# LoRA kernel: fifth PSUM bank for building the A table, regrouped loads and stores with some stores on the Activation queue, and a reworked last-two-duo tail that adds x on the tensor engine

A Trainium2 kernel in raw Bass, reviewed for correctness before it was run.

## The reference

~~~python
import numpy as np
import jax
import jax.numpy as jnp
def _softmax(x, axis=-1):
    return jax.nn.softmax(x, axis=axis)
def _gelu(x):
    return jax.nn.gelu(x, approximate=True)
def _silu(x):
    return jax.nn.silu(x)
def _sigmoid(x):
    return jax.nn.sigmoid(x)
def _layernorm(x, axis=-1, eps=1e-05):
    m = jnp.mean(x, axis=axis, keepdims=True)
    v = jnp.var(x, axis=axis, keepdims=True)
    return (x - m) / jnp.sqrt(v + eps)
def _scatter_add(tgt, idx, src, axis=0):
    return tgt.at[idx].add(src)
def _segment_sum(src, seg, n):
    return jax.ops.segment_sum(src, seg, n)
kernel_name = 'mk_cond_resid_d1_seqx_r4_3d6235'
def setup_inputs(seed: int=0):
    np.random.seed(seed)
    _w = jnp.asarray
    def _rec_inputs():
        import jax
        import jax.numpy as jnp
        _rk = jax.random.key(seed)
        x = -0.000125 + 0.9999 * jax.random.normal(jax.random.fold_in(_rk, 1), (64, 64, 1024), jnp.float32)
        _lenS = 64 - jax.random.randint(jax.random.fold_in(_rk, 7), (64,), 0, max(1, 64 // 4) + 1, jnp.int32)
        _lenS2 = 64 - jax.random.randint(jax.random.fold_in(_rk, 8), (64,), 0, max(1, 64 // 4) + 1, jnp.int32)
        itok_B_3_7 = jax.random.randint(jax.random.fold_in(_rk, 11), (64,), 3, 8, jnp.int32)
        return (x, itok_B_3_7)
    x, itok_B_3_7 = _rec_inputs()
    def _L0_cond_setup():
        import jax, jax.numpy as jnp
        import numpy as np
        RANK = 16
        ALPHA = 16.0
        SCALING = ALPHA / RANK
        N_ADAPTERS = 8
        IN_F = 1024
        OUT_F = 1024
        BATCH = 4
        SEQ = 512
        key = jax.random.key(seed)
        kx, ka, kb, ki = jax.random.split(key, 4)
        x = jax.random.normal(kx, (BATCH, SEQ, IN_F), dtype=jnp.float32)
        A = jax.random.normal(ka, (N_ADAPTERS, OUT_F, RANK), dtype=jnp.float32) * 0.02
        B = jax.random.normal(kb, (N_ADAPTERS, RANK, IN_F), dtype=jnp.float32) * 0.02
        adapter_ids = jax.random.randint(ki, (BATCH,), 0, N_ADAPTERS, dtype=jnp.int32)
        return {'x': x, 'A': A, 'B': B, 'adapter_ids': adapter_ids}
    _L0_cond_all = _L0_cond_setup()
    _L0_cond_in = {k: v for k, v in _L0_cond_all.items() if k in ('A', 'B')}
    del _L0_cond_all
    return {'x': x, 'itok_B_3_7': itok_B_3_7, 'L0_cond_A': _L0_cond_in['A'], 'L0_cond_B': _L0_cond_in['B']}
def reference(x, itok_B_3_7, L0_cond_A, L0_cond_B):
    import jax
    import jax.numpy as jnp
    def _L0_cond_ref(x, A, B, adapter_ids):
        import jax, jax.numpy as jnp
        import numpy as np
        RANK = 16
        ALPHA = 16.0
        SCALING = ALPHA / RANK
        N_ADAPTERS = 8
        IN_F = 1024
        OUT_F = 1024
        BATCH = 4
        SEQ = 512
        B_sel = B[adapter_ids]
        A_sel = A[adapter_ids]
        Bx = jnp.einsum('bni,bri->bnr', x, B_sel)
        out = jnp.einsum('bnr,bor->bno', Bx, A_sel)
        return out * SCALING
    x = x + _L0_cond_ref(x, L0_cond_A, L0_cond_B, itok_B_3_7)
    return x
_drawn_inputs = setup_inputs
def setup_inputs(seed=0):
    import zlib
    import numpy as np
    out = dict(_drawn_inputs(seed))
    spreads = {}
    factors = {}
    for name, (base, spread) in spreads.items():
        noise = np.random.default_rng([zlib.crc32(name.encode()), seed]).standard_normal(out[name].shape)
        drawn = base * np.exp(spread * noise) if base else spread * noise
        out[name] = jnp.asarray(drawn.astype(out[name].dtype))
    for name, factor in factors.items():
        out[name] = (out[name] * factor).astype(out[name].dtype)
    return out
~~~

## The kernel before

This version passed the check below.

~~~python
from contextlib import ExitStack
import numpy as np
import concourse.bass as bass
from concourse import mybir
def lora_kernel(nc: bass.Bass, x: bass.AP, ids: bass.AP, a_in: bass.AP, b_in: bass.AP, out: bass.AP):
    F32, F32R, I32 = mybir.dt.float32, mybir.dt.float32r, mybir.dt.int32
    ALU = mybir.AluOpType
    SEQS, SEQ, D = x.shape
    ADAPTERS, RANK, _ = b_in.shape
    P = 128
    CHUNKS = D // P
    PER_TILE = P // SEQ
    DUO_SEQS = 2 * PER_TILE
    DUOS = SEQS // DUO_SEQS
    TILES = 2 * DUOS
    BANK = 512
    HALF = CHUNKS // 2
    HALVES = D // BANK
    J = BANK // P
    QUAD = 2 * RANK
    K_UP = 4 * RANK
    UNITS = 4
    B_UNITS = 2
    A_BANKS = 4
    A_BY_ACT = (1, 3, 5)
    A_BY_DVE = (0, 2, 4, 6, 7)
    B_HOME, A_HOME, PARTS_HOME, TURNED_HOME = TILES - 1, TILES - 2, TILES - 4, TILES - 6
    B_OWN = CHUNKS * RANK
    WARM_UPS = 21
    SQUARE = 2 * RANK
    PAIRS = ADAPTERS // 2
    PER_ROW = BANK // SQUARE
    SPLITS = 2
    PER_SPLIT = PAIRS // SPLITS
    rows = x.rearrange("s t d -> (s t) d").rearrange("(n p) d -> p n d", p=P)
    out_rows = out.rearrange("s t d -> (s t) d").rearrange("(n p) d -> p n d", p=P)
    LOADS = [(t, t + 1) for t in range(6)] + [(t, t + 2) for t in range(6, 12, 2)]
    LOADS += [(t, t + 4) for t in range(12, 24, 4)] + [(24, 26), (26, 30), (30, 32)]
    STORES = ([(t, t + 4) for t in range(0, 12, 4)] + [(t, t + 2) for t in range(12, 24, 2)]
              + [(t, t + 1) for t in range(24, TILES)])
    LOAD_OF = {tile: n for n, (first, end) in enumerate(LOADS) for tile in range(first, end)}
    ctx = ExitStack()
    with ctx:
        def sb(name, shape, dt=F32):
            return ctx.enter_context(nc.sbuf_tensor(name, shape, dt))
        def pb(name, shape):
            return ctx.enter_context(nc.psum_tensor(name, shape, F32))
        def sem(name):
            return ctx.enter_context(nc.semaphore(name))
        x_all = sb("x_all", [P, TILES, D])
        id_row = sb("id_row", [1, SEQS], I32)
        b_table = sb("b_table", [P, ADAPTERS * B_OWN])
        a_table = sb("a_table", [P, ADAPTERS * BANK], F32R)
        ident = sb("ident", [P, P])
        twice = sb("twice", [P, P], F32R)
        x_t = [sb(f"x_t{i}", [P, CHUNKS, 2, P]) for i in range(2)]
        b_duo = [sb(f"b_duo{i}", [P, DUO_SEQS, CHUNKS, QUAD]) for i in range(2)]
        bx_parts = [sb(f"bx_parts{i}", [P, DUO_SEQS, P], F32R) for i in range(2)]
        a_duo = [sb(f"a_duo{i}", [P, DUO_SEQS, BANK], F32R) for i in range(2)]
        b_nat = x_all[:, B_HOME, :]
        a_nat = x_all[:, A_HOME, :]
        a_parts = x_all[:, PARTS_HOME:A_HOME, :].rearrange("p n d -> p (n d)")
        a_turned = x_all[:, TURNED_HOME:PARTS_HOME, :].rearrange("p n d -> p (n d)")
        a_rounded = a_duo[1]
        t_bank = [pb(f"t_bank{i}", [P, BANK]) for i in range(2)]
        bx_bank = [pb(f"bx_bank{i}", [P, BANK]) for i in range(2)]
        y_banks = [pb(f"y_banks{i}", [P, D]) for i in range(2)]
        ids_loaded = sem("ids_loaded")
        a_loaded = sem("a_loaded")
        b_loaded = sem("b_loaded")
        x_loaded = [sem(f"x_loaded{n}") for n in range(len(LOADS))]
        stored = sem("stored")
        ident_steps = sem("ident_steps")
        parts_zeroed = sem("parts_zeroed")
        twice_zeroed = sem("twice_zeroed")
        twice_filled = sem("twice_filled")
        a_high_done = sem("a_high_done")
        a_rest_done = sem("a_rest_done")
        a_turned_done = sem("a_turned_done")
        a_rounded_done = sem("a_rounded_done")
        t_filled = sem("t_filled")
        t_copied = sem("t_copied")
        a_filled = sem("a_filled")
        a_copied_act = sem("a_copied_act")
        a_copied_dve = sem("a_copied_dve")
        a_gathered = sem("a_gathered")
        b_gathered = sem("b_gathered")
        bx_done = sem("bx_done")
        high_done = sem("high_done")
        rest_done = sem("rest_done")
        parts_done = sem("parts_done")
        y_filled = sem("y_filled")
        y_drained = sem("y_drained")
        block = ctx.enter_context(nc.Block())
        def a_bank(a):
            half = a % A_BANKS // 2
            return y_banks[a % 2][:, half * BANK:(half + 1) * BANK]
        def a_raw(split):
            size = PER_SPLIT * PER_ROW * RANK
            return a_nat[:, split * size:(split + 1) * size].rearrange("p (l r) -> p l r", r=RANK)
        def a_part(split, part):
            size = PER_SPLIT * BANK
            return (a_parts[:, split * size:(split + 1) * size]
                    .rearrange("p (l t r) -> p l t r", t=2, r=RANK)[:, :, part, :])
        def a_columns(a):
            return a_table[:, a * BANK:(a + 1) * BANK].rearrange("k (i m) -> k m i", i=SQUARE)
        def a_filled_columns(a):
            return a_bank(a).rearrange("k (m i) -> k m i", i=SQUARE)
        def own_tokens(duo, first_row, end_row):
            blocks = (bx_parts[duo % 2][first_row:end_row, :, :]
                      .rearrange("k (t s) (b n) -> k t (s b) n", t=2, b=PER_TILE))
            return blocks[:, :, 0::PER_TILE + 1, :]
        @block.sync
        def _(sp):
            sp.dma_start(a_nat.rearrange("p (j w) -> p j w", j=PAIRS),
                         a_in.rearrange("a (b m) r -> (a b) (m r)", m=PER_ROW).rearrange("(j p) w -> p j w", j=PAIRS)
                         ).then_inc(a_loaded, 16)
            for n, (first, end) in enumerate(LOADS):
                if end > TURNED_HOME:
                    sp.wait_ge(t_filled, B_UNITS)
                    sp.wait_ge(a_rounded_done, PAIRS)
                sp.dma_start(x_all[:, first:end, :], rows[:, first:end, :]).then_inc(x_loaded[n], 16)
            for first, end in STORES:
                sp.wait_ge(y_drained, end)
                sp.dma_start(out_rows[:, first:end, :], x_all[:, first:end, :]).then_inc(stored, 16)
            sp.wait_ge(stored, 16 * len(STORES))
        @block.gpsimd
        def _(pool):
            nc.gpsimd.memset(ident[:, :], 0.0).then_inc(ident_steps, 1)
            pool.wait_ge(ident_steps, 1)
            nc.gpsimd.affine_select(out=ident[:, :], in_=ident[:, :], compare_op=ALU.not_equal, fill=1.0,
                                    base=0, pattern=[[-1, P]], channel_multiplier=1).then_inc(ident_steps, 1)
            for i in range(2):
                nc.gpsimd.memset(bx_parts[i][:, :, :].bitcast(F32), 0.0).then_inc(parts_zeroed, 1)
            nc.gpsimd.memset(twice[:, :].bitcast(F32), 0.0).then_inc(twice_zeroed, 1)
            pool.wait_ge(ids_loaded, 16)
            def adapters_of(duo):
                return nc.values_load_multi_w_load_instructions(
                    id_row[0:1, duo * DUO_SEQS:(duo + 1) * DUO_SEQS], engines=[pool.engine],
                    min_val=0, max_val=ADAPTERS - 1,
                    skip_runtime_bounds_check_because="the ids are indices of the adapters")[1]
            def round_a(j):
                pool.wait_ge(a_turned_done, j + 1)
                nc.gpsimd.tensor_copy(a_rounded[:, j, :], a_turned[:, j * BANK:(j + 1) * BANK]
                                      ).then_inc(a_rounded_done, 1)
            def gather_b(duo, adapters):
                if duo >= 2:
                    pool.wait_ge(bx_done, duo - 1)
                for k in range(DUO_SEQS):
                    last = nc.gpsimd.tensor_copy(b_duo[duo % 2][:, k, :, :].rearrange("p c (e r) -> p c e r", e=2),
                                                 b_table[:, bass.ds(adapters[k] * B_OWN, B_OWN)]
                                                 .rearrange("p (c r) -> p c r", c=CHUNKS).unsqueeze(2)
                                                 .to_broadcast([P, CHUNKS, 2, RANK]))
                last.then_inc(b_gathered, 1)
            def gather_a(duo, adapters):
                if duo >= 2:
                    pool.wait_ge(y_filled, 2 * (duo - 1))
                for k in range(DUO_SEQS):
                    last = nc.gpsimd.tensor_copy(a_duo[duo % 2][:, k, :],
                                                 a_table[:, bass.ds(adapters[k] * BANK, BANK)])
                last.then_inc(a_gathered, 1)
            here = adapters_of(0)
            for j in range(PAIRS):
                round_a(j)
                if j == PAIRS // 2 - 1:
                    pool.wait_ge(t_copied, B_UNITS)
                    gather_b(0, here)
            for duo in range(DUOS):
                if duo + 1 < DUOS:
                    after = adapters_of(duo + 1)
                    gather_b(duo + 1, after)
                if duo == 0:
                    pool.wait_ge(a_copied_act, len(A_BY_ACT))
                    pool.wait_ge(a_copied_dve, len(A_BY_DVE))
                gather_a(duo, here)
                here = after
        @block.tensor
        def _(pe):
            pe.wait_ge(ident_steps, 2)
            for _ in range(WARM_UPS):
                nc.tensor.transpose(t_bank[0][:, 0:P], ident[:, :], ident[:, :])
            pe.wait_ge(b_loaded, 16)
            for unit in range(B_UNITS):
                for c in range(HALF):
                    last = nc.tensor.transpose(bx_bank[unit][:, c * P:(c + 1) * P],
                                               b_nat[:, (unit * HALF + c) * P:(unit * HALF + c + 1) * P], ident[:, :])
                last.then_inc(t_filled, 1)
            def a_pair(j):
                pe.wait_ge(a_rounded_done, j + 1)
                if j == 0:
                    pe.wait_ge(twice_filled, PAIRS)
                for e in range(2):
                    before = 2 * j + e - A_BANKS
                    if before in A_BY_ACT:
                        pe.wait_ge(a_copied_act, A_BY_ACT.index(before) + 1)
                    if before in A_BY_DVE:
                        pe.wait_ge(a_copied_dve, A_BY_DVE.index(before) + 1)
                    half = slice(e * K_UP, (e + 1) * K_UP)
                    last = nc.tensor.matmul(a_bank(2 * j + e), twice[half, :], a_rounded[half, j, :],
                                            start=True, stop=True)
                last.then_inc(a_filled, 1)
            def transpose_unit(duo, unit):
                tile, half = unit // 2, unit % 2
                load = LOAD_OF[2 * duo + tile]
                if unit == 0 or half == 0 and load > LOAD_OF[2 * duo]:
                    pe.wait_ge(x_loaded[load], 16)
                if duo or unit >= 2:
                    pe.wait_ge(t_copied, B_UNITS + UNITS * duo + unit - 1)
                for c in range(HALF):
                    at = (half * HALF + c) * P
                    last = nc.tensor.transpose(t_bank[unit % 2][:, c * P:(c + 1) * P],
                                               x_all[:, 2 * duo + tile, at:at + P], ident[:, :])
                last.then_inc(t_filled, 1)
            def down(duo, first, end):
                if first == 0:
                    pe.wait_ge(b_gathered, duo + 1)
                pe.wait_ge(t_copied, B_UNITS + UNITS * duo + (3 if end <= HALF else 4))
                for c in range(first, end):
                    for k in range(DUO_SEQS):
                        tile, s = k // PER_TILE, k % PER_TILE
                        last = nc.tensor.matmul(bx_bank[duo % 2][k * QUAD:(k + 1) * QUAD, 0:SEQ],
                                                b_duo[duo % 2][:, k, c, :],
                                                x_t[duo % 2][:, c, tile, s * SEQ:(s + 1) * SEQ],
                                                start=(c == 0), stop=(c == CHUNKS - 1))
                if end == CHUNKS:
                    last.then_inc(bx_done, 1)
            def up(duo):
                pe.wait_ge(a_gathered, duo + 1)
                pe.wait_ge(parts_done, duo + 1)
                for tile in range(2):
                    if duo == 0:
                        pe.wait_ge(a_copied_act, len(A_BY_ACT))
                        pe.wait_ge(a_copied_dve, len(A_BY_DVE))
                    else:
                        pe.wait_ge(y_drained, 2 * (duo - 1) + tile + 1)
                    for s in range(PER_TILE):
                        for h in range(HALVES):
                            ranks = slice(h * K_UP, (h + 1) * K_UP)
                            k = tile * PER_TILE + s
                            last = nc.tensor.matmul(y_banks[tile][:, h * BANK:(h + 1) * BANK],
                                                    bx_parts[duo % 2][ranks, k, :], a_duo[duo % 2][ranks, k, :],
                                                    start=(s == 0), stop=(s == PER_TILE - 1))
                    last.then_inc(y_filled, 1)
            transpose_unit(0, 0)
            transpose_unit(0, 1)
            transpose_unit(0, 2)
            transpose_unit(0, 3)
            a_pair(0)
            a_pair(1)
            for duo in range(DUOS):
                if duo + 1 < DUOS:
                    transpose_unit(duo + 1, 0)
                    transpose_unit(duo + 1, 1)
                down(duo, 0, HALF)
                if duo == 0:
                    a_pair(2)
                if duo + 1 < DUOS:
                    transpose_unit(duo + 1, 2)
                    transpose_unit(duo + 1, 3)
                if duo == 0:
                    a_pair(3)
                down(duo, HALF, CHUNKS)
                if duo:
                    up(duo - 1)
            up(DUOS - 1)
        @block.scalar
        def _(act):
            act.dma_start(b_nat, b_in.rearrange("a r i -> (a r) i")).then_inc(b_loaded, 16)
            act.dma_start(id_row[:, :], ids.rearrange("(o s) -> o s", o=1)).then_inc(ids_loaded, 16)
            def double_parts(duo):
                act.wait_ge(rest_done, duo + 1)
                nc.scalar.copy(own_tokens(duo, K_UP, 2 * K_UP),
                               own_tokens(duo, 0, K_UP)).then_inc(parts_done, 1)
            act.wait_ge(a_loaded, 16)
            for split in range(SPLITS):
                nc.scalar.copy(a_part(split, 0).bitcast(F32R), a_raw(split)).then_inc(a_high_done, 1)
            for unit in range(B_UNITS):
                act.wait_ge(t_filled, unit + 1)
                nc.scalar.copy(
                    b_table[:, :].rearrange("p (a c r) -> p c a r", a=ADAPTERS, c=CHUNKS)
                    [:, unit * HALF:(unit + 1) * HALF],
                    bx_bank[unit][:, :].rearrange("p (c a r) -> p c a r", c=HALF, a=ADAPTERS)).then_inc(t_copied, 1)
            def copy_x(duo, unit):
                tile, half = unit // 2, unit % 2
                act.wait_ge(t_filled, B_UNITS + UNITS * duo + unit + 1)
                nc.scalar.copy(x_t[duo % 2][:, half * HALF:(half + 1) * HALF, tile, :],
                               t_bank[unit % 2][:, :].rearrange("p (c n) -> p c n", c=HALF)).then_inc(t_copied, 1)
            def copy_a(a):
                act.wait_ge(a_filled, a // 2 + 1)
                nc.scalar.copy(a_columns(a), a_filled_columns(a)).then_inc(a_copied_act, 1)
            def split_high(duo):
                act.wait_ge(bx_done, duo + 1)
                if duo < 2:
                    act.wait_ge(parts_zeroed, duo + 1)
                else:
                    act.wait_ge(y_filled, 2 * (duo - 1))
                for k in range(DUO_SEQS):
                    s = k % PER_TILE
                    last = nc.scalar.copy(bx_parts[duo % 2][0:QUAD, k, s * SEQ:(s + 1) * SEQ],
                                          bx_bank[duo % 2][k * QUAD:(k + 1) * QUAD, 0:SEQ])
                last.then_inc(high_done, 1)
            for unit in range(UNITS):
                copy_x(0, unit)
            copy_a(A_BY_ACT[0])
            for duo in range(DUOS):
                if duo + 1 < DUOS:
                    copy_x(duo + 1, 0)
                    copy_x(duo + 1, 1)
                if duo == 0:
                    copy_a(A_BY_ACT[1])
                if duo:
                    double_parts(duo - 1)
                if duo + 1 < DUOS:
                    copy_x(duo + 1, 2)
                    copy_x(duo + 1, 3)
                if duo == 0:
                    copy_a(A_BY_ACT[2])
                split_high(duo)
            double_parts(DUOS - 1)
        @block.vector
        def _(dve):
            for half in range(HALVES):
                dve.wait_ge(twice_zeroed, 1)
                dve.wait_ge(ident_steps, 2)
                for e in range(2):
                    quad = slice((2 * e + half) * SQUARE, (2 * e + half + 1) * SQUARE)
                    nc.vector.tensor_copy(twice[quad, half * K_UP:(half + 1) * K_UP].rearrange("p (e k) -> p e k", e=2),
                                          ident[quad, quad].unsqueeze(1).to_broadcast([SQUARE, 2, SQUARE])
                                          ).then_inc(twice_filled, 1)
            for split in range(SPLITS):
                dve.wait_ge(a_high_done, split + 1)
                nc.vector.tensor_tensor(a_part(split, 1).bitcast(F32R), a_raw(split), a_part(split, 0),
                                        ALU.subtract).then_inc(a_rest_done, 1)
                dve.wait_ge(a_rest_done, split + 1)
                for j in range(split * PER_SPLIT, (split + 1) * PER_SPLIT):
                    columns = slice(j * BANK, (j + 1) * BANK)
                    nc.vector.transpose(a_turned[:, columns], a_parts[:, columns]).then_inc(a_turned_done, 1)
            for a in A_BY_DVE:
                dve.wait_ge(a_filled, a // 2 + 1)
                nc.vector.tensor_copy(a_columns(a), a_filled_columns(a)).then_inc(a_copied_dve, 1)
            def split_rest(duo):
                dve.wait_ge(high_done, duo + 1)
                for k in range(DUO_SEQS):
                    s = k % PER_TILE
                    cols = slice(s * SEQ, (s + 1) * SEQ)
                    last = nc.vector.tensor_tensor(bx_parts[duo % 2][QUAD:K_UP, k, cols],
                                                   bx_bank[duo % 2][k * QUAD:(k + 1) * QUAD, 0:SEQ],
                                                   bx_parts[duo % 2][0:QUAD, k, cols], ALU.subtract)
                last.then_inc(rest_done, 1)
            def add_x(duo, tile):
                dve.wait_ge(y_filled, 2 * duo + tile + 1)
                here = x_all[:, 2 * duo + tile, :]
                product = y_banks[tile][:, :]
                nc.vector.tensor_tensor(here, product, here, ALU.add).then_inc(y_drained, 1)
            split_rest(0)
            for duo in range(1, DUOS):
                add_x(duo - 1, 0)
                split_rest(duo)
                add_x(duo - 1, 1)
            add_x(DUOS - 1, 0)
            add_x(DUOS - 1, 1)
def kernel(x, itok_B_3_7, L0_cond_A, L0_cond_B):
    import concourse.bacc as bacc
    from concourse.bass_utils import run_bass_kernel_spmd
    nc = bacc.Bacc("TRN2", target_bir_lowering=False, num_devices=1)
    arrays, args = {}, []
    for name, a in (("x", x), ("ids", itok_B_3_7), ("A", L0_cond_A), ("B", L0_cond_B)):
        a = np.ascontiguousarray(a)
        arrays[f"in_{name}"] = a
        args.append(nc.dram_tensor(f"in_{name}", a.shape, mybir.dt.from_np(a.dtype), kind="ExternalInput").ap())
    out = nc.dram_tensor("out_y", x.shape, mybir.dt.float32, kind="ExternalOutput").ap()
    lora_kernel(nc, *args, out)
    return run_bass_kernel_spmd(nc, [arrays], core_ids=[0]).results[0]["out_y"]
~~~

## The change

The change shortens the start and the end of the kernel. At the start, a fifth PSUM bank, borrowed from `bx_bank[1]`, lets the A-table matmuls run earlier, and the first three stores move to the Activation queue. At the end, tile 29 and half of tile 31 are summed in PSUM: an identity matmul puts x there, the LoRA products accumulate on top, and ScalarE copies the sum out. VectorE then has less work after the last matmul, and the tail is spread over three engines.

~~~diff
--- before.py
+++ after.py
@@ -20,9 +20,10 @@
     QUAD = 2 * RANK
     K_UP = 4 * RANK
     UNITS = 4
     B_UNITS = 2
-    A_BANKS = 4
+    A_BANKS = 5
+    A_BANK_OF = (0, 1, 2, 3, 4, 0, 1, 2)
     A_BY_ACT = (1, 3, 5)
     A_BY_DVE = (0, 2, 4, 6, 7)
     B_HOME, A_HOME, PARTS_HOME, TURNED_HOME = TILES - 1, TILES - 2, TILES - 4, TILES - 6
     B_OWN = CHUNKS * RANK
@@ -33,12 +34,12 @@
     SPLITS = 2
     PER_SPLIT = PAIRS // SPLITS
     rows = x.rearrange("s t d -> (s t) d").rearrange("(n p) d -> p n d", p=P)
     out_rows = out.rearrange("s t d -> (s t) d").rearrange("(n p) d -> p n d", p=P)
-    LOADS = [(t, t + 1) for t in range(6)] + [(t, t + 2) for t in range(6, 12, 2)]
-    LOADS += [(t, t + 4) for t in range(12, 24, 4)] + [(24, 26), (26, 30), (30, 32)]
-    STORES = ([(t, t + 4) for t in range(0, 12, 4)] + [(t, t + 2) for t in range(12, 24, 2)]
-              + [(t, t + 1) for t in range(24, TILES)])
+    LOADS = [(t, t + 1) for t in range(4)] + [(t, t + 2) for t in range(4, 10, 2)]
+    LOADS += [(t, t + 4) for t in range(10, 30, 4)] + [(30, 32)]
+    STORES_BY_ACT = {5: (0, 4), 7: (4, 8), 9: (8, 12)}
+    STORES = [(12, 16)] + [(t, t + 2) for t in range(16, 24, 2)] + [(t, t + 1) for t in range(24, TILES)]
     LOAD_OF = {tile: n for n, (first, end) in enumerate(LOADS) for tile in range(first, end)}
     ctx = ExitStack()
     with ctx:
         def sb(name, shape, dt=F32):
@@ -90,23 +91,27 @@
         rest_done = sem("rest_done")
         parts_done = sem("parts_done")
         y_filled = sem("y_filled")
         y_drained = sem("y_drained")
+        sum_filled = sem("sum_filled")
+        sum_copied = sem("sum_copied")
         block = ctx.enter_context(nc.Block())
         def a_bank(a):
-            half = a % A_BANKS // 2
-            return y_banks[a % 2][:, half * BANK:(half + 1) * BANK]
+            n = A_BANK_OF[a]
+            if n == A_BANKS - 1:
+                return bx_bank[1][:, :]
+            return y_banks[n % 2][:, n // 2 * BANK:(n // 2 + 1) * BANK]
         def a_raw(split):
             size = PER_SPLIT * PER_ROW * RANK
             return a_nat[:, split * size:(split + 1) * size].rearrange("p (l r) -> p l r", r=RANK)
         def a_part(split, part):
             size = PER_SPLIT * BANK
             return (a_parts[:, split * size:(split + 1) * size]
                     .rearrange("p (l t r) -> p l t r", t=2, r=RANK)[:, :, part, :])
         def a_columns(a):
-            return a_table[:, a * BANK:(a + 1) * BANK].rearrange("k (i m) -> k m i", i=SQUARE)
+            return a_table[:, a * BANK:(a + 1) * BANK].rearrange("k (i m) -> k i m", i=SQUARE)
         def a_filled_columns(a):
-            return a_bank(a).rearrange("k (m i) -> k m i", i=SQUARE)
+            return a_bank(a).rearrange("k (m i) -> k i m", i=SQUARE)
         def own_tokens(duo, first_row, end_row):
             blocks = (bx_parts[duo % 2][first_row:end_row, :, :]
                       .rearrange("k (t s) (b n) -> k t (s b) n", t=2, b=PER_TILE))
             return blocks[:, :, 0::PER_TILE + 1, :]
@@ -120,11 +125,18 @@
                     sp.wait_ge(t_filled, B_UNITS)
                     sp.wait_ge(a_rounded_done, PAIRS)
                 sp.dma_start(x_all[:, first:end, :], rows[:, first:end, :]).then_inc(x_loaded[n], 16)
             for first, end in STORES:
-                sp.wait_ge(y_drained, end)
+                if end <= TILES - 3:
+                    sp.wait_ge(y_drained, end)
+                elif end == TILES - 2:
+                    sp.wait_ge(sum_copied, HALVES)
+                else:
+                    sp.wait_ge(y_drained, first)
+                if end == TILES:
+                    sp.wait_ge(sum_copied, HALVES + 1)
                 sp.dma_start(out_rows[:, first:end, :], x_all[:, first:end, :]).then_inc(stored, 16)
-            sp.wait_ge(stored, 16 * len(STORES))
+            sp.wait_ge(stored, 16 * (len(STORES) + len(STORES_BY_ACT)))
         @block.gpsimd
         def _(pool):
             nc.gpsimd.memset(ident[:, :], 0.0).then_inc(ident_steps, 1)
             pool.wait_ge(ident_steps, 1)
@@ -189,9 +201,9 @@
                 pe.wait_ge(a_rounded_done, j + 1)
                 if j == 0:
                     pe.wait_ge(twice_filled, PAIRS)
                 for e in range(2):
-                    before = 2 * j + e - A_BANKS
+                    before = A_BANK_OF[2 * j + e] if 2 * j + e >= A_BANKS else None
                     if before in A_BY_ACT:
                         pe.wait_ge(a_copied_act, A_BY_ACT.index(before) + 1)
                     if before in A_BY_DVE:
                         pe.wait_ge(a_copied_dve, A_BY_DVE.index(before) + 1)
@@ -213,8 +225,10 @@
                 last.then_inc(t_filled, 1)
             def down(duo, first, end):
                 if first == 0:
                     pe.wait_ge(b_gathered, duo + 1)
+                    if duo == 1:
+                        pe.wait_ge(a_copied_dve, A_BY_DVE.index(A_BANKS - 1) + 1)
                 pe.wait_ge(t_copied, B_UNITS + UNITS * duo + (3 if end <= HALF else 4))
                 for c in range(first, end):
                     for k in range(DUO_SEQS):
                         tile, s = k // PER_TILE, k % PER_TILE
@@ -250,20 +264,55 @@
             for duo in range(DUOS):
                 if duo + 1 < DUOS:
                     transpose_unit(duo + 1, 0)
                     transpose_unit(duo + 1, 1)
+                if duo == 0:
+                    a_pair(2)
                 down(duo, 0, HALF)
                 if duo == 0:
-                    a_pair(2)
+                    a_pair(3)
                 if duo + 1 < DUOS:
                     transpose_unit(duo + 1, 2)
                     transpose_unit(duo + 1, 3)
-                if duo == 0:
-                    a_pair(3)
                 down(duo, HALF, CHUNKS)
-                if duo:
+                if 0 < duo < DUOS - 1:
                     up(duo - 1)
-            up(DUOS - 1)
+            def product(bank, duo, k, h, start, stop):
+                ranks = slice(h * K_UP, (h + 1) * K_UP)
+                return nc.tensor.matmul(bank, bx_parts[duo % 2][ranks, k, :], a_duo[duo % 2][ranks, k, :],
+                                        start=start, stop=stop)
+            def x_into(bank, tile, h):
+                nc.tensor.matmul(bank, ident[:, :], x_all[:, tile, :][:, h * BANK:(h + 1) * BANK],
+                                 start=True, stop=False)
+            before, end = DUOS - 2, DUOS - 1
+            for h in range(HALVES):
+                x_into(t_bank[h][:, :], TILES - 3, h)
+            pe.wait_ge(a_gathered, before + 1)
+            pe.wait_ge(parts_done, before + 1)
+            pe.wait_ge(y_drained, 2 * before - 1)
+            for s in range(PER_TILE):
+                for h in range(HALVES):
+                    last = product(y_banks[0][:, h * BANK:(h + 1) * BANK], before, s, h, s == 0, s == PER_TILE - 1)
+            last.then_inc(y_filled, 1)
+            for s in range(PER_TILE):
+                for h in range(HALVES):
+                    last = product(t_bank[h][:, :], before, PER_TILE + s, h, False, s == PER_TILE - 1)
+            last.then_inc(sum_filled, 1)
+            pe.wait_ge(a_gathered, end + 1)
+            pe.wait_ge(parts_done, end + 1)
+            pe.wait_ge(y_drained, 2 * before)
+            for s in range(PER_TILE):
+                for h in range(HALVES):
+                    last = product(y_banks[1][:, h * BANK:(h + 1) * BANK], end, s, h, s == 0, s == PER_TILE - 1)
+            last.then_inc(y_filled, 1)
+            pe.wait_ge(y_drained, 2 * before + 1)
+            for s in range(PER_TILE):
+                last = product(y_banks[0][:, 0:BANK], end, PER_TILE + s, 0, s == 0, s == PER_TILE - 1)
+            last.then_inc(y_filled, 1)
+            x_into(bx_bank[before % 2][:, :], TILES - 1, 1)
+            for s in range(PER_TILE):
+                last = product(bx_bank[before % 2][:, :], end, PER_TILE + s, 1, False, s == PER_TILE - 1)
+            last.then_inc(sum_filled, 1)
         @block.scalar
         def _(act):
             act.dma_start(b_nat, b_in.rearrange("a r i -> (a r) i")).then_inc(b_loaded, 16)
             act.dma_start(id_row[:, :], ids.rearrange("(o s) -> o s", o=1)).then_inc(ids_loaded, 16)
@@ -302,22 +351,36 @@
             for unit in range(UNITS):
                 copy_x(0, unit)
             copy_a(A_BY_ACT[0])
             for duo in range(DUOS):
+                if duo in STORES_BY_ACT:
+                    first, end = STORES_BY_ACT[duo]
+                    act.wait_ge(y_drained, end)
+                    act.dma_start(out_rows[:, first:end, :], x_all[:, first:end, :]).then_inc(stored, 16)
                 if duo + 1 < DUOS:
                     copy_x(duo + 1, 0)
                     copy_x(duo + 1, 1)
                 if duo == 0:
                     copy_a(A_BY_ACT[1])
+                if duo == DUOS - 1:
+                    split_high(duo)
                 if duo:
                     double_parts(duo - 1)
                 if duo + 1 < DUOS:
                     copy_x(duo + 1, 2)
                     copy_x(duo + 1, 3)
                 if duo == 0:
                     copy_a(A_BY_ACT[2])
-                split_high(duo)
+                if duo + 1 < DUOS:
+                    split_high(duo)
             double_parts(DUOS - 1)
+            act.wait_ge(sum_filled, 1)
+            for h in range(HALVES):
+                nc.scalar.copy(x_all[:, TILES - 3, :][:, h * BANK:(h + 1) * BANK],
+                               t_bank[h][:, :]).then_inc(sum_copied, 1)
+            act.wait_ge(sum_filled, 2)
+            nc.scalar.copy(x_all[:, TILES - 1, :][:, BANK:D],
+                           bx_bank[(DUOS - 2) % 2][:, :]).then_inc(sum_copied, 1)
         @block.vector
         def _(dve):
             for half in range(HALVES):
                 dve.wait_ge(twice_zeroed, 1)
@@ -352,14 +415,21 @@
                 here = x_all[:, 2 * duo + tile, :]
                 product = y_banks[tile][:, :]
                 nc.vector.tensor_tensor(here, product, here, ALU.add).then_inc(y_drained, 1)
             split_rest(0)
-            for duo in range(1, DUOS):
+            for duo in range(1, DUOS - 1):
                 add_x(duo - 1, 0)
                 split_rest(duo)
                 add_x(duo - 1, 1)
-            add_x(DUOS - 1, 0)
-            add_x(DUOS - 1, 1)
+            split_rest(DUOS - 1)
+            add_x(DUOS - 2, 0)
+            dve.wait_ge(y_filled, TILES - 2)
+            here = x_all[:, TILES - 2, :]
+            product = y_banks[1][:, :]
+            nc.vector.tensor_tensor(here, product, here, ALU.add).then_inc(y_drained, 1)
+            dve.wait_ge(y_filled, TILES - 1)
+            first_half = x_all[:, TILES - 1, :][:, 0:BANK]
+            nc.vector.tensor_tensor(first_half, y_banks[0][:, 0:BANK], first_half, ALU.add).then_inc(y_drained, 1)
 def kernel(x, itok_B_3_7, L0_cond_A, L0_cond_B):
     import concourse.bacc as bacc
     from concourse.bass_utils import run_bass_kernel_spmd
     nc = bacc.Bacc("TRN2", target_bir_lowering=False, num_devices=1)
~~~

## The check

The check is the build for the chip, then a run in the instruction-level simulator with its race detector on. The run must end, and the outputs must be finite and agree with the reference within bounds. The ways it can end:

A. it passes
B. a data race: two accesses to the same memory (SBUF, PSUM or DRAM) that nothing orders, a PSUM bank conflict among them
C. a semaphore race: a wait that different increments can meet, or an increment or clear that is not ordered with a wait and can change what the wait sees
D. deadlock or hang: instructions wait on each other for ever, whether the build finds the cycle, the simulator stops, or the run times out
E. NaN or inf turns up in an output or on the way
F. wrong values: finite, but they differ from the reference by more than the check allows
G. a read of memory that was never written or still holds another tile's data, or an access out of bounds
H. the build refuses the kernel: no space, an operand or instruction that the hardware rules do not allow, or a check of the builder such as low-precision accumulation
I. the chip stops the program with an error

## The review, before the run

**PSUM in the A-table phase.** `A_BANK_OF = (0, 1, 2, 3, 4, 0, 1, 2)` reuses a bank only for adapters 5, 6 and 7.
- Adapter 5 waits for adapter 0 (`a_copied_dve` ≥ 1), 6 for 1 (`a_copied_act` ≥ 1) and 7 for 2 (`a_copied_dve` ≥ 2). These match the copy orders in `A_BY_DVE` and `A_BY_ACT`.
- Adapter 4 goes to `bx_bank[1]`, whose earlier content is the second B unit. PE has already waited for `t_copied` ≥ 5 in `transpose_unit(1, 0)`, and that copy is count 2.
- The next writer of the bank is `down(1, 0, HALF)`. It waits for `A_BY_DVE.index(4) + 1` = 3, which is adapter 4's copy.
- `a_columns` and `a_filled_columns` both change to `k i m`, so column m*32+i still lands at i*16+m.

**Deadlock at the start.** `a_pair(2)` now precedes `down(0, 0, HALF)` and needs `a_rounded_done` 3. Pool reaches that after `gather_b(0)`, which needs only `t_copied` 2. `a_pair(3)` precedes `transpose_unit(1, 2)`, and its waits on `a_copied_act` and `a_copied_dve` are met by `copy_a(1)` on ACT and adapters 0 and 2 on DVE, all earlier in their streams. No cycle results.

**Tail, counts.** `up` runs for duos 0 to 13, so `y_filled` is 28. The DVE loop ends with `y_drained` = 28.
- Tile 28: PE waits for `y_drained` ≥ 27, the drain of `y_banks[0]` by `add_x(13, 0)`. `y_filled` becomes 29, which `add_x(14, 0)` awaits.
- Tile 30: PE waits for 28, the drain of `y_banks[1]`. `y_filled` becomes 30 and DVE waits for `TILES - 2` = 30.
- Tile 31, first half: PE waits for 29. `y_filled` becomes 31 and DVE waits for 31.
- Pool and ACT waits on `y_filled` never exceed 28, so the new tail does not change their meaning.

**Tail, borrowed banks.** `x_into(t_bank[h])` follows `down(15, HALF, CHUNKS)`, which waited for `t_copied` ≥ 66. That is every copy (2 + 64). `bx_bank[0]` was last read by `split_rest(14)`; `parts_done` ≥ 15 implies `rest_done` ≥ 15. Each bank is started over all 512 columns and 128 partitions with `start=True`, so the later `start=False` products accumulate. No other group starts in those banks meanwhile.

**Tail, SBUF.** ACT overwrites tile 29 after `sum_filled` 1, and half of tile 31 after `sum_filled` 2. Both increments sit on matmuls behind the `x_into` reads in PE order. On tile 31, DVE touches columns 0:512 while PE reads and ACT writes 512:1024, so the ranges are disjoint.

**ACT reordering.** `split_high(15)` moves ahead of `double_parts(14)`. It writes `bx_parts[1]`, guarded by `y_filled` ≥ 28, while `double_parts(14)` uses `bx_parts[0]`. `split_rest(14)` needs only `high_done` 15, already given in the previous trip. `split_high` runs once per duo. `double_parts(15)` comes before the `sum_filled` waits, so PE's `parts_done` ≥ 16 is reachable.

**Stores.** Tile 28 waits for `y_drained` 29, tile 29 for `sum_copied` 2, tile 30 for `y_drained` 30, and tile 31 for `y_drained` 31 plus `sum_copied` 3. The ACT stores wait for 4, 8 and 12, reached well before those trips without help from ACT's later code. The final wait is 16 × (13 + 3) = 256, every store, so mixing two queues on `stored` leaves no ambiguous wait.

**Loads.** The 13 loads cover tiles 0 to 31 once. `(22, 26)` stops at `TURNED_HOME`; `(26, 30)` and `(30, 32)` keep the staging waits. PE waits at each new load.

**Numerics and build.** The identity matmul is fp32 with 512 moving columns, one PSUM bank, inside the limit the Trainium skill's TensorE page gives. `down` already uses fp32 matmuls, and accumulation stays fp32. The total semaphore count is unchanged: two fewer load semaphores, two new ones.

Least trust goes to the mixed group in `t_bank` and `bx_bank[0]`, where an fp32 start is followed by float32r accumulation. Each instruction has consistent operands and an fp32 output, so no rule shown refuses it.

Chances: A 0.90, B 0.03, C 0.01, D 0.015, E 0.005, F 0.015, G 0.005, H 0.015, I 0.005.

Forecast: A

## The result

The version passed the check. It also gave the right result on a Trainium2 chip.

## Which parts matter

Each of these was run through the same check:

- the change without its part at lines 124 to 217 (from `sp.wait_ge(y_drained, end)`) of the kernel before: failed with a data race ("PsumBankConflict: PSUM bank conflict (core 0): PE WRITE(bx_bank1) and the earlier DVE READ(bx_bank1) both use PSUM bank 3, partitions 0-31, and nothing orders them: the earlier instruction is DVE instruction #13 and engine PE is only synchronized with DVE instructions through #12. Two engines may not access one 2048-byte PSUM bank within the same 32-partition quadrant at the same time, reads included and whether or not their bytes overlap (here partitions 0-127 on DVE and 0-31 on PE): the bank is one single-ported RAM per partition and the hardware does ")
- the change without its part at lines 254 to 265 (from `down(duo, 0, HALF)`) of the kernel before: deadlocked ("DeadlockException: Deadlock detected! / simulate(): machine quiescent with 8 timeline(s) still parked — deadlock: /   core 0 I-2608: parked on SemWait { wait: SyncWait { sync_type: semaphore, id: 138, ant_name: Some("sum_filled"), wait_mode: sem_ge_imm, wait_value: Some(1), wait_reg: None }, receive_overhead_ns: 8 }")
- the change without its part at lines 318 to 361 (from `split_high(duo)`) of the kernel before: failed with a data race ("RaceCondition: Single-core race (core 0) / WRITE(bx_parts1) without proper synchronization with prior op WRITE(bx_parts1) which is Activation instruction #151, but this WRITE is only synchronized with Activation instructions through #150. / Prior Instruction I-2601 : ACT TensorCopy wait:S[y_filled]>=28 out=[dt.float32r@bx_parts1_set:[[512, 32], [1, 64]]] in=[dt.float32@bx_bank1_set:[[512, 32], [1, 64]]] ")

## Why

**The borrowed bank.** Adapter 4's product goes to `bx_bank[1]`, which DVE copies out and which `down(1, 0, HALF)` writes next. The only line that orders that copy before the write is `pe.wait_ge(a_copied_dve, A_BY_DVE.index(A_BANKS - 1) + 1)`, a wait for 3. `down`'s other waits are on Pool and ACT, and neither has waited for that copy before the increments awaited.

The first run decides this. With that guard among the lines left out, PE's write of `bx_bank1` was unordered against a DVE read. The message says DVE instruction #13, with PE synchronized through #12. Counting from 1 without waits, DVE issues four `twice` copies, two groups of one subtract and two transposes, and then the copies of adapters 0, 2 and 4 as #11, #12 and #13. Through #12 fits `a_pair(3)`, which waits for `a_copied_dve` 2 before reusing adapter 2's bank. Partitions 0-31 fit the first `QUAD` rows of `down`; an A-table matmul writes all 128.

The new `before` expression was left out in that run too. The old one with `A_BANKS = 5` gives 0, 1 and 2 for adapters 5, 6 and 7 and -1 for adapter 4, so it emits the same waits.

**One `split_high` per duo.** In the last trip it moves ahead of `double_parts(14)`, and the old call becomes `if duo + 1 < DUOS:`. The third run kept the early call and restored the unconditional one (ACT's sum copies and DVE's new ending were left out too), so `split_high(15)` stood in the stream twice. The second wrote `bx_parts1` again with nothing ordering it after the first.

The numbers fit if ACT's DMAs are counted: 145 copies through trip 14, plus two loads and three stores, put the last copy of `split_high(14)` at #150 and the first of `split_high(15)` at #151. `double_parts(14)` waits for `rest_done` 15, which follows `high_done` 15, hence "through #150".

**The tail belongs together.** In the second run PE kept its old ending. ACT, at the end of its stream after `double_parts(15)`, waits for `sum_filled` 1, and PE then holds no instruction that increments it. No cycle is needed. Eight timelines were parked; the printed message names this one.

**Counts.** Tile 29 and half of tile 31 leave through `sum_copied`. `y_filled` and `y_drained` therefore end at 31: 29 for tile 28, 30 for tile 30, 31 for the first half of tile 31. The old store wait `sp.wait_ge(y_drained, end)` would ask for 32 at the last store, which never comes. The first run left the new store waits out as well, but stopped on the bank conflict, so this slip is not run by itself.

**Sums in PSUM.** `x_into` writes whole banks with `start=True, stop=False`, and the products follow with start `False`. The Trainium skill's PSUM page says a start clears the written-bits of its bank over the quadrants it writes, and later matmuls add where the bit is set. No other start enters those banks in between. On a chip, a product with `start=True` would have dropped x (not run).

The two `t_bank` banks are free because `down(15, HALF, CHUNKS)` waited for `t_copied` 66. `bx_bank[0]` is free because `parts_done` 15 follows `split_rest(14)`.

**Not settled.** No run isolates the new loads, the ACT stores, the `k i m` view, the earlier `a_pair` calls or the single tail waits. The whole version's pass and its right result on a chip cover them only together.

## On a chip

A simulator pass leaves open whether the chip accumulates float32r products onto an fp32 identity product in one bank as the simulator does, and whether real timing meets a PSUM collision, which the Trainium skill's PSUM page says ends in an error status. This version also gave the right result on a Trainium2 chip, which answers the first for what was run there and speaks for the second; nothing shown says how often it was run or with which inputs.

## The review in hindsight

The forecast was right. Two of its steps are borne out by runs. The first found that the next writer of `bx_bank[1]` is `down(1, 0, HALF)` and that its wait for 3 is adapter 4's copy; without that part the race is reported on this bank. The second is "`split_high` runs once per duo"; with the old call restored, the race is a repeated write of `bx_parts1`.

The place given least trust, the mixed fp32 and float32r groups, was not probed by any run with a part left out. The whole version's pass and the chip result speak for it.

One step was asserted rather than counted: the ACT stores are "reached well before those trips". The count bears it out. `y_drained` 4, 8 and 12 come from `add_x(1, 1)`, `add_x(3, 1)` and `add_x(5, 1)`, which DVE issues after `split_rest` of duos 2, 4 and 6. Those, and the `up(1)`, `up(3)` and `up(5)` that fill the banks, need nothing of ACT after trips 2, 4 and 6, and ACT waits for these counts in trips 5, 7 and 9.

## What to carry to other kernels

When a PSUM bank is lent to another phase, find the first instruction that takes it back and the wait, there or earlier on its engine, that covers the borrower's last reader; a wait on a different engine's semaphore helps only where its increment follows that reader through waits. When a call moves to another place in a loop, check that the old call is switched off for that trip, since a second execution can race with the first. When work moves to a new semaphore, recount both the old and the new one: every wait needs an increment still in the code.
